# A change to a kernel

A Trainium2 kernel in Tile. Each change is traced through the code before it is run; then its result is given, and at the end why.

## The inputs

From the reference program:

~~~python
kernel_name = 'mk_conv_attn_hybrid_d2_conv_nhwc96_667c4a'
~~~

The reference program's inputs, by name, type and shape:

~~~text
x: float32 [8, 64, 64, 96]
L0_conv_in_proj_w: float32 [384, 96]
L0_conv_conv_w: float32 [192, 1, 3, 3]
L0_conv_conv_b: float32 [192]
L0_conv_x_proj_weight: float32 [4, 38, 192]
L0_conv_dt_projs_weight: float32 [4, 192, 6]
L0_conv_dt_projs_bias: float32 [4, 192]
L0_conv_A_logs: float32 [768, 16]
L0_conv_Ds: float32 [768]
L0_conv_ln_w: float32 [192]
L0_conv_ln_b: float32 [192]
L0_conv_out_proj_w: float32 [96, 192]
L1_attn_Wqkv: float32 [96, 288]
L1_attn_bqkv: float32 [288]
L1_attn_Wff: float32 [96, 96]
L1_attn_bff: float32 [96]
L1_ffn_W1: float32 [384, 96]
L1_ffn_b1: float32 [384]
L1_ffn_W2: float32 [96, 384]
L1_ffn_b2: float32 [96]
~~~

## The kernel

This version passes the check below.

~~~python
from contextlib import ExitStack
from types import SimpleNamespace
import numpy as np
import concourse.bass as bass
from concourse import mybir
from concourse._compat import with_exitstack
F32 = mybir.dt.float32
F16 = mybir.dt.float16
F8 = mybir.dt.float8e5
AF = mybir.ActivationFunctionType
ALU = mybir.AluOpType
PSUM = bass.MemoryType.PSUM
DRAM = bass.MemoryType.DRAM
P = 128
HH = WW = 64
L = HH * WW
DM = 96
DI = 192
HC = 96
NS = 16
NR = 6
ND = 4
NG = 32
HID = 384
NT = L // P
CH = 512
NCH = L // CH
T = 512
NST = L // T
NSTEP = 2 * NST
TB = T // P
G = 3
GC = DI // G
NX = 2 * (NR + 2 * NS) + 1
XB = 2 * NR + 1
XC = XB + 2 * NS
DPT = P // NS
NJ = DI // DPT
TPH = HC // DPT
PIECES = ((0, 0, 0, 64, 0), (1, 0, 64, 96, 0), (1, 1, 0, 32, 32), (2, 1, 32, 96, 0))
DOUBLE = 2 * WW * DI
WIDE = 3 * WW * DI
FEED = "DADADADADAAAPAPA"
@with_exitstack
def hybrid_block(ctx, tc, x, out, w):
    nc = tc.nc
    NB = x.shape[0]
    const = ctx.enter_context(tc.tile_pool(name="const", bufs=1))
    dram = ctx.enter_context(tc.tile_pool(name="dram", bufs=2, space=DRAM))
    k = weights(tc, const, w)
    pool = ctx.enter_context(tc.tile_pool(name="scan", bufs=1))
    psum = ctx.enter_context(tc.tile_pool(name="psum", bufs=1, space=PSUM))
    with tc.manual_schedule():
        k.tables = lambda: nc.scalar.preload_act_table_set("natural_log_exp_and_others")
        run(tc, pool, psum, dram, x, out, k, NB)
def weights(tc, const, w):
    nc = tc.nc
    def tile(name, shape, dtype=F32, pool=const):
        return pool.tile(shape, dtype, tag=name, name=name)
    def load(name, shape, src, dtype=F32, pool=const):
        t = tile(name, shape, dtype, pool)
        nc.sync.dma_start(out=t, in_=src)
        return t
    k = SimpleNamespace()
    k.ident = load("ident", [P, P], w["c_ident"])
    k.group = load("group", [DM, DM], w["c_group"])
    k.heads = load("heads", [DM, DM], w["c_heads"])
    k.last = load("last", [1, DM + 1], w["c_last"])
    k.w_in = load("w_in", [DM, 2 * DI], w["w_in"])
    k.w_kv = load("w_kv", [DM + 1, 2 * DM], w["w_kv"])
    k.w_qT = load("w_qT", [DM, DM + 1], w["w_qT"])
    k.w_ff = load("w_ff", [DM, DM], w["w_ff"])
    k.b_ff = load("b_ff", [1, DM], w["b_ff"])
    k.eps = tile("eps", [P, 1])
    nc.vector.memset(k.eps, 1e-5)
    k.one = tile("one", [P, 1])
    nc.vector.memset(k.one, 1.0)
    k.wf = tile("wf", [DM + 1, 9, DI])
    k.wx = tile("wx", [P, 2, G, NX])
    k.ws = tile("ws", [2 * NR + 1, 2, G, P])
    k.xb = tile("xb", [NX, 1])
    k.a_neg = tile("a_neg", [P, 2, G, NS])
    k.skip = tile("skip", [P, G, P])
    k.w_ln = tile("w_ln", [HC, 2, DM])
    k.b_ln = tile("b_ln", [HC, 2, DM])
    k.w1q = tile("w1q", [DM, HID], F8)
    k.w2q = tile("w2q", [P, 3, DM], F8)
    k.b1q = tile("b1q", [P, 3])
    k.b2q = tile("b2q", [P, 4, DM])
    nc.gpsimd.memset(k.wf, 0.0)
    nc.gpsimd.memset(k.wx, 0.0)
    nc.gpsimd.memset(k.ws, 0.0)
    nc.vector.tensor_copy(k.xb, k.ident[0:NX, 2 * NR : 2 * NR + 1])
    with nc.allow_non_contiguous_dma(reason="weights, once"), tc.tile_pool(
        name="prep", bufs=1
    ) as prep, tc.tile_pool(name="prep2", bufs=2) as prep2, tc.tile_pool(
        name="prepp", bufs=2, space=PSUM
    ) as pp:
        dd = tile("dd", [P, 2, G], pool=prep)
        for d in range(2):
            for g, a, lo, hi, at in PIECES:
                rows = slice(d * GC + at, d * GC + at + hi - lo)
                for first, n, name in ((0, NR, "w_dt"), (XB, NS, "w_b"), (XC, NS, "w_c")):
                    nc.sync.dma_start(
                        out=k.wx[rows, :, g, first + d * n : first + (d + 1) * n], in_=w[name][lo:hi, a, d::2, :]
                    )
                nc.sync.dma_start(out=dd[rows, :, g], in_=w["ds"][lo:hi, a, d::2])
                for q in range(2):
                    bias = w["b_step"][lo:hi, 2 * q + d, a : a + 1].rearrange("i o -> o i")
                    nc.sync.dma_start(out=k.ws[2 * NR : 2 * NR + 1, q, g, rows], in_=bias)
            for q in range(2):
                nc.sync.dma_start(
                    out=k.ws[d * NR : (d + 1) * NR, q, :, d * GC : (d + 1) * GC],
                    in_=w["w_step"][:, 2 * q + d, :].rearrange("r (g i) -> r g i", i=GC),
                )
                logs = w["a_logs"][:, 2 * q + d, :].rearrange("(i n) j -> j i n", n=NS)
                for j in range(NJ):
                    lo = d * GC + j % (GC // DPT) * DPT
                    nc.sync.dma_start(out=k.a_neg[lo : lo + DPT, q, j // (GC // DPT), :], in_=logs[j])
        nc.scalar.activation(k.a_neg, k.a_neg, AF.Exp)
        nc.vector.tensor_scalar(k.a_neg, k.a_neg, -1.0, None, ALU.mult)
        both = tile("both", [P, G], pool=prep)
        nc.vector.tensor_tensor(both, dd[:, 0, :], dd[:, 1, :], ALU.add)
        for g in range(G):
            nc.vector.tensor_scalar(k.skip[:, g, :], k.ident, both[:, g : g + 1], None, ALU.mult)
        conv_w = load("conv_w", [HC, 2, 9], w["conv_w"], pool=prep)
        for a in range(2):
            nc.sync.dma_start(
                out=k.wf[DM : DM + 1, 4, a * HC : (a + 1) * HC], in_=w["conv_b"][:, a : a + 1].rearrange("p o -> o p")
            )
            ps = pp.tile([HC, DM], F32, tag="ps", name="ps")
            nc.tensor.transpose(ps, k.w_in[:, a * HC : (a + 1) * HC], k.ident[:DM, :DM])
            turned = prep2.tile([HC, DM], F32, tag="turned", name="turned")
            nc.vector.tensor_copy(turned, ps)
            for i in range(9):
                tap = prep2.tile([HC, DM], F32, tag="tap", name="tap")
                nc.vector.tensor_scalar(tap, turned, conv_w[:, a, i : i + 1], None, ALU.mult)
                ps = pp.tile([DM, HC], F32, tag="ps", name="ps")
                nc.tensor.transpose(ps, tap, k.ident[:HC, :HC])
                nc.vector.tensor_copy(k.wf[0:DM, i, a * HC : (a + 1) * HC], ps)
        w_out = load("w_out", [HC, 2, DM], w["w_out"], pool=prep)
        ln_w = load("ln_w", [HC, 2], w["ln_w"], pool=prep)
        ln_b = load("ln_b", [HC, 2], w["ln_b"], pool=prep)
        for a in range(2):
            nc.vector.tensor_scalar(k.w_ln[:, a, :], w_out[:, a, :], ln_w[:, a : a + 1], None, ALU.mult)
            nc.vector.tensor_scalar(k.b_ln[:, a, :], w_out[:, a, :], ln_b[:, a : a + 1], None, ALU.mult)
        s = load("w1s", [DM, HID], w["w1"], pool=prep)
        nc.vector.tensor_copy(k.w1q, s, saturate=False)
        s = load("w2s", [P, 3, DM], w["w2"], pool=prep)
        nc.vector.tensor_copy(k.w2q, s, saturate=False)
        s = load("b1s", [P, 3], w["b1"], pool=prep)
        s8 = tile("b1e", [P, 3], F8, prep)
        nc.vector.tensor_copy(s8, s, saturate=False)
        nc.vector.tensor_copy(k.b1q, s8)
        s = tile("b2s", [P, 4, DM], pool=prep)
        nc.sync.dma_start(out=s, in_=w["b2"].unsqueeze(1).to_broadcast([P, 4, DM]))
        s8 = tile("b2e", [P, 4, DM], F8, prep)
        nc.vector.tensor_copy(s8, s, saturate=False)
        nc.vector.tensor_copy(k.b2q, s8)
    return k
def rsqrt(nc, pool, k, v, shape, tag):
    p = shape[0]
    r = pool.tile(shape, F32, tag=tag + "r", name=tag + "r")
    s = pool.tile(shape, F32, tag=tag + "s", name=tag + "s")
    nc.scalar.activation(r, v, AF.Ln, bias=k.eps[:p])
    nc.scalar.activation(r, r, AF.Exp, scale=-0.5)
    yield
    nc.vector.tensor_tensor(s, r, r, ALU.mult)
    nc.vector.scalar_tensor_tensor(s, v, k.eps[:p], s, ALU.add, ALU.mult)
    nc.vector.tensor_scalar(s, s, -0.5, 1.5, ALU.mult, ALU.add)
    nc.vector.tensor_tensor(r, r, s, ALU.mult)
    return r
def front(tc, bank, x, k, at, b):
    nc = tc.nc
    tokens = x[b].rearrange("(t p) c -> p t c", p=P)
    with tc.tile_pool(name=f"f1_{b}", bufs=1) as p1, tc.tile_pool(name=f"f2_{b}", bufs=2) as p2:
        xts = {}
        def fetch(c):
            xts[c % NCH] = p2.tile([P, 4, DM], F32, tag="xt", name="xt")
            nc.sync.dma_start(out=xts[c % NCH], in_=tokens[:, 4 * (c % NCH) : 4 * (c % NCH) + 4, :])
        def turned(c):
            ps = bank([DM, CH], "pt")
            xt = xts.pop(c)
            for i in range(4):
                nc.tensor.transpose(ps[:, i * P : (i + 1) * P], xt[:, i, :], k.ident)
            return ps
        stats = p1.tile([DM, NCH, 6], F32, tag="stats", name="stats")
        fetch(0)
        yield
        for c in range(NCH):
            fetch(c + 1)
            nc.vector.bn_stats(stats[:, c, :], turned(c))
            yield
        mv = p1.tile([DM, 2], F32, tag="mv", name="mv")
        nc.vector.bn_aggr(mv, stats.rearrange("p c s -> p (c s)"))
        yield
        gs = bank([DM, 1], "gs")
        nc.tensor.matmul(gs, k.group, mv[:, 0:1], start=True, stop=True)
        mean = p1.tile([DM, 1], F32, tag="mean", name="mean")
        nc.vector.tensor_copy(mean, gs)
        dev = p1.tile([DM, 1], F32, tag="dev", name="dev")
        nc.vector.tensor_tensor(dev, mv[:, 0:1], mean, ALU.subtract)
        mom = p1.tile([DM, 1], F32, tag="mom", name="mom")
        nc.vector.scalar_tensor_tensor(mom, dev, dev, mv[:, 1:2], ALU.mult, ALU.add)
        yield
        gv = bank([DM, 1], "gv")
        nc.tensor.matmul(gv, k.group, mom, start=True, stop=True)
        var = p1.tile([DM, 1], F32, tag="var", name="var")
        nc.vector.tensor_copy(var, gv)
        yield
        rstd = yield from rsqrt(nc, p1, k, var, [DM, 1], "g")
        shift = p1.tile([DM, 1], F32, tag="shift", name="shift")
        nc.vector.scalar_tensor_tensor(shift, mean, -1.0, rstd, ALU.mult, ALU.mult)
        yield
        xps = [p1.tile([DM + 1, 10, WW + 2], F32, tag=f"xp{i}", name=f"xp{i}") for i in range(3)]
        for xp in xps:
            nc.gpsimd.memset(xp[0:DM], 0.0)
            nc.gpsimd.memset(xp[DM : DM + 1], 1.0)
        yield
        def normed(c):
            xp = xps[c % 3]
            if c + 1 < NCH:
                fetch(c + 1)
            nc.scalar.activation(
                xp[0:DM, 1:9, 1 : WW + 1], turned(c).rearrange("p (h w) -> p h w", w=WW),
                AF.Identity, scale=rstd, bias=shift,
            )
            if c > 0:
                nc.gpsimd.tensor_copy(xps[(c - 1) % 3][0:DM, 9:10, 1 : WW + 1], xp[0:DM, 1:2, 1 : WW + 1])
            if c + 1 < NCH:
                nc.gpsimd.tensor_copy(xps[(c + 1) % 3][0:DM, 0:1, 1 : WW + 1], xp[0:DM, 8:9, 1 : WW + 1])
            else:
                nc.gpsimd.memset(xp[0:DM, 9:10, :], 0.0)
        normed(0)
        yield
        for c in range(NCH):
            if c + 1 < NCH:
                normed(c + 1)
                yield
            xp = xps[c % 3]
            pre = p1.tile([HC, 4, CH], F32, tag="pre", name="pre")
            for a in range(2):
                ps = bank([HC, CH], "pc")
                for i in range(9):
                    dy, dx = i // 3, i % 3
                    nc.tensor.matmul(
                        ps.rearrange("p (h w) -> p h w", w=WW), k.wf[:, i, a * HC : (a + 1) * HC],
                        xp[:, dy : dy + 8, dx : dx + WW], start=(i == 0), stop=(i == 8),
                    )
                    if i < 8:
                        yield
                nc.vector.tensor_copy(pre[:, a, :], ps)
                yield
            for a in range(2):
                ps = bank([HC, CH], "pz")
                nc.tensor.matmul(
                    ps.rearrange("p (h w) -> p h w", w=WW), k.w_in[:, DI + a * HC : DI + (a + 1) * HC],
                    xp[0:DM, 1:9, 1 : WW + 1], start=True, stop=True,
                )
                nc.vector.tensor_copy(pre[:, 2 + a, :], ps)
                yield
            act = p1.tile([HC, 4, CH], F32, tag="act", name="act")
            nc.scalar.activation(act, pre, AF.Silu)
            k.tables()
            nc.sync.dma_start(out=at.gate[:, :, c * CH : (c + 1) * CH], in_=act[:, 2:4, :])
            yield
            rows = p2.tile([P, 4, DI], F32, tag="rows", name="rows")
            for j in range(2):
                ps = bank([P, 2, DI], "pr")
                for i in range(2):
                    n = 2 * j + i
                    for a in range(2):
                        nc.tensor.transpose(
                            ps[:, i, a * HC : (a + 1) * HC], act[:, a, n * P : (n + 1) * P], k.ident[:HC, :HC]
                        )
                nc.scalar.copy(rows[:, 2 * j : 2 * j + 2, :], ps)
                yield
            image = at.image[0 : HH * DOUBLE].rearrange("(n y x) -> y n x", y=2, x=DOUBLE)
            for y in range(2):
                for again in range(2):
                    view = image[y, 4 * c : 4 * c + 4, again * WW * DI : (again + 1) * WW * DI]
                    nc.sync.dma_start(
                        out=view.rearrange("n (x c) -> x n c", c=DI), in_=rows[y * WW : (y + 1) * WW]
                    )
            yield
    with tc.tile_pool(name=f"f3_{b}", bufs=2) as p2:
        uts = {}
        def walk(c):
            ut = uts[c] = p2.tile([P, TB, G, 2, GC], F32, tag="ut", name="ut")
            for d in range(2):
                stride = (2 * WW + 1) * DI if d == 0 else (2 * WW - 1) * DI
                for v in range(2):
                    first = (c * (T // HH) + v + d * WW) * DI
                    view = at.image[first : first + HH * stride].rearrange("(h x) -> h x", x=stride)
                    view = view[:, 0 : TB * 2 * DI].rearrange("h (k x) -> h k x", k=TB)[:, :, 0:DI]
                    for g in range(G):
                        nc.sync.dma_start(
                            out=ut[v * HH : (v + 1) * HH, :, g, d, :], in_=view[:, :, g * GC : (g + 1) * GC]
                        )
        walk(0)
        yield
        for c in range(NST):
            if c + 1 < NST:
                walk(c + 1)
                yield
            ut = uts.pop(c)
            u = p2.tile([P, G, T], F32, tag="u", name="u")
            for g in range(G):
                ps = bank([P, T], "pu")
                for i in range(TB):
                    nc.tensor.transpose(
                        ps[:, i * P : (i + 1) * P], ut[:, i, g].rearrange("p d i -> p (d i)"), k.ident
                    )
                nc.scalar.copy(u[:, g, :], ps)
                yield
            for d in range(2):
                nc.sync.dma_start(
                    out=at.seq[d][:, c * T : (c + 1) * T].rearrange("(g i) t -> i g t", i=GC),
                    in_=u[d * GC : (d + 1) * GC],
                )
            yield
def tail(tc, bank, x, out, k, at, b):
    nc = tc.nc
    tokens = x[b].rearrange("(t p) c -> p t c", p=P)
    def normalise(pool, ps, dst, tag):
        st = pool.tile([P, 4, 6], F32, tag=tag + "st", name=tag + "st")
        mv = pool.tile([P, 4, 2], F32, tag=tag + "mv", name=tag + "mv")
        for i in range(4):
            nc.vector.bn_stats(st[:, i, :], ps[:, i, :])
            nc.vector.bn_aggr(mv[:, i, :], st[:, i, :])
        yield
        r = yield from rsqrt(nc, pool, k, mv[:, :, 1], [P, 4], tag)
        for i in range(4):
            nc.vector.tensor_scalar(dst[:, i, :], ps[:, i, :], mv[:, i, 0:1], r[:, i : i + 1], ALU.subtract, ALU.mult)
        yield
    with tc.tile_pool(name=f"t1_{b}", bufs=1) as p1:
        gram = p1.tile([DM + 1, DM + 1], F32, tag="gram", name="gram")
        with tc.tile_pool(name=f"t2_{b}", bufs=2) as p2:
            got = {}
            def fetch(c):
                s = slice(4 * c, 4 * c + 4)
                ys = [p2.tile([P, 4, DI], F32, tag=f"y{d}", name=f"y{d}") for d in range(2)]
                xc = p2.tile([P, 4, DM], F32, tag="xc", name="xc")
                gate = p2.tile([HC, 2, CH], F32, tag="gate", name="gate")
                for y, src in zip(ys, at.wide):
                    rows = src[0 : HH * WIDE].rearrange("(n y x) -> y n x", y=2, x=WIDE)
                    for v in range(2):
                        view = rows[v, s, WW * DI : 2 * WW * DI].rearrange("n (x c) -> x n c", c=DI)
                        nc.sync.dma_start(out=y[v * WW : (v + 1) * WW], in_=view)
                nc.sync.dma_start(out=xc, in_=tokens[:, s, :])
                nc.sync.dma_start(out=gate, in_=at.gate[:, :, c * CH : (c + 1) * CH])
                got[c] = (ys, xc, gate)
            fetch(0)
            xa = p1.tile([P, 4, DM + 1], F32, tag="xa", name="xa")
            nc.gpsimd.memset(xa, 1.0)
            yield
            for c in range(NCH):
                if c + 1 < NCH:
                    fetch(c + 1)
                    yield
                ys, xc, gate = got.pop(c)
                yn = p1.tile([P, 4, DI], F32, tag="yn", name="yn")
                for j in range(2):
                    ps = bank([P, 2, DI], "ps")
                    for i in range(2):
                        for d in range(2):
                            nc.tensor.matmul(
                                ps[:, i, :], k.ident, ys[d][:, 2 * j + i, :],
                                start=(d == 0), stop=(d == 1), skip_group_check=True,
                            )
                        yield
                    st = p1.tile([P, 2, 6], F32, tag="st", name="st")
                    mv = p1.tile([P, 2, 2], F32, tag="mv", name="mv")
                    for i in range(2):
                        nc.vector.bn_stats(st[:, i, :], ps[:, i, :])
                        nc.vector.bn_aggr(mv[:, i, :], st[:, i, :])
                    yield
                    r = yield from rsqrt(nc, p1, k, mv[:, :, 1], [P, 2], "n")
                    for i in range(2):
                        nc.vector.tensor_scalar(
                            yn[:, 2 * j + i, :], ps[:, i, :], mv[:, i, 0:1], r[:, i : i + 1], ALU.subtract, ALU.mult
                        )
                    yield
                yg = p1.tile([HC, 2, CH], F32, tag="yg", name="yg")
                for a in range(2):
                    ps = bank([HC, CH], "py")
                    for i in range(4):
                        nc.tensor.transpose(ps[:, i * P : (i + 1) * P], yn[:, i, a * HC : (a + 1) * HC], k.ident)
                    nc.vector.tensor_tensor(yg[:, a, :], ps, gate[:, a, :], ALU.mult)
                    yield
                po = bank([P, 4, DM], "po")
                nc.tensor.matmul(
                    po.rearrange("p a c -> p (a c)"), k.ident, xc.rearrange("p a c -> p (a c)"),
                    start=True, stop=False, skip_group_check=True,
                )
                yield
                for i in range(4):
                    tok = slice(i * P, (i + 1) * P)
                    for a in range(2):
                        nc.tensor.matmul(
                            po[:, i, :], yg[:, a, tok], k.w_ln[:, a, :], start=False, stop=False, skip_group_check=True
                        )
                        nc.tensor.matmul(
                            po[:, i, :], gate[:, a, tok], k.b_ln[:, a, :], start=False, stop=(a == 1), skip_group_check=True
                        )
                    if i < 3:
                        yield
                t = p2.tile([P, 4, DM], F32, tag="t", name="t")
                nc.scalar.copy(t, po)
                nc.sync.dma_start(out=at.mid[:, 4 * c : 4 * c + 4, :], in_=t)
                yield from normalise(p1, po, xa[:, :, 0:DM], "a")
                ps = bank([DM + 1, DM + 1], "pg")
                for i in range(4):
                    nc.tensor.matmul(ps, xa[:, i, :], xa[:, i, :], start=(i == 0), stop=(i == 3))
                if c == 0:
                    nc.vector.tensor_copy(gram, ps)
                else:
                    nc.vector.tensor_tensor(gram, gram, ps, ALU.add)
                yield
                ps = bank([DM + 1, CH], "pt")
                for i in range(4):
                    nc.tensor.transpose(ps[:, i * P : (i + 1) * P], xa[:, i, :], k.ident)
                xaT = p2.tile([DM + 1, CH], F32, tag="xaT", name="xaT")
                nc.scalar.copy(xaT, ps)
                nc.sync.dma_start(out=at.turned[:, c * CH : (c + 1) * CH], in_=xaT)
                yield
        def small(shape, name, lhsT, rhs):
            ps = bank(shape, "p" + name)
            nc.tensor.matmul(ps, lhsT, rhs, start=True, stop=True)
            s = p1.tile(shape, F32, tag=name, name=name)
            nc.vector.tensor_copy(s, ps)
            yield
            return s
        gk = yield from small([DM + 1, DM], "gk", gram, k.w_kv[:, 0:DM])
        vk = yield from small([DM, DM], "vk", k.w_kv[:, DM : 2 * DM], gk)
        nc.vector.tensor_tensor(vk, vk, k.heads, ALU.mult)
        yield
        kf = yield from small([DM, DM], "kf", vk, k.w_ff)
        pw = bank([DM + 1, DM], "pw")
        nc.tensor.matmul(pw, k.w_qT, kf, start=True, stop=False)
        nc.tensor.matmul(pw, k.last, k.b_ff, start=False, stop=True)
        w_att = p1.tile([DM + 1, DM], F32, tag="w_att", name="w_att")
        nc.vector.tensor_copy(w_att, pw)
        yield
        with tc.tile_pool(name=f"t3_{b}", bufs=2) as p2:
            def refetch(c):
                xaT = p2.tile([DM + 1, CH], F32, tag="xaT", name="xaT")
                nc.sync.dma_start(out=xaT, in_=at.turned[:, c * CH : (c + 1) * CH])
                t = p2.tile([P, 4, DM], F32, tag="t", name="t")
                nc.sync.dma_start(out=t, in_=at.mid[:, 4 * c : 4 * c + 4, :])
                got[c] = (xaT, t)
            refetch(0)
            yield
            for c in range(NCH):
                if c + 1 < NCH:
                    refetch(c + 1)
                xaT, t = got.pop(c)
                po = bank([P, 4, DM], "po")
                nc.tensor.matmul(
                    po.rearrange("p a c -> p (a c)"), k.ident, t.rearrange("p a c -> p (a c)"),
                    start=True, stop=False, skip_group_check=True,
                )
                yield
                for i in range(4):
                    nc.tensor.matmul(
                        po[:, i, :], xaT[:, i * P : (i + 1) * P], w_att, start=False, stop=True, skip_group_check=True
                    )
                nc.scalar.copy(t, po)
                xf = p2.tile([P, 4, DM], F32, tag="xf", name="xf")
                yield from normalise(p2, po, xf, "f")
                ps = bank([DM, CH], "pq")
                for i in range(4):
                    nc.tensor.transpose(ps[:, i * P : (i + 1) * P], xf[:, i, :], k.ident)
                xq = p2.tile([DM, CH], F8, tag="xq", name="xq")
                nc.vector.tensor_copy(xq, ps, saturate=False)
                yield
                hq = p2.tile([P, 3, CH], F8, tag="hq", name="hq")
                for m in range(3):
                    ph = bank([P, CH], "ph")
                    nc.tensor.matmul(ph, k.w1q[:, m * P : (m + 1) * P], xq, start=True, stop=True)
                    h16 = p2.tile([P, CH], F16, tag="h16", name="h16")
                    nc.scalar.copy(h16, ph)
                    yield
                    nc.vector.tensor_scalar(h16, h16, k.b1q[:, m : m + 1], 0.0, ALU.add, ALU.max)
                    nc.vector.tensor_copy(hq[:, m, :], h16, saturate=False)
                    yield
                po = bank([P, 4, DM], "po")
                for i in range(4):
                    for m in range(3):
                        nc.tensor.matmul(
                            po[:, i, :], hq[:, m, i * P : (i + 1) * P], k.w2q[:, m, :], start=(m == 0), stop=(m == 2)
                        )
                y16 = p2.tile([P, 4, DM], F16, tag="y16", name="y16")
                nc.scalar.copy(y16, po)
                yield
                nc.vector.tensor_tensor(y16, y16, k.b2q, ALU.add)
                nc.vector.tensor_tensor(t, t, y16, ALU.add)
                nc.sync.dma_start(out=out[b].rearrange("(t p) c -> p t c", p=P)[:, 4 * c : 4 * c + 4, :], in_=t)
                yield
def run(tc, pool, psum, dram, x, out, w, NB):
    nc = tc.nc
    steps = [
        (b, q, c) for b in range(NB) for q in range(2) for c in (range(NST) if q == 0 else range(NST - 1, -1, -1))
    ]
    total = len(steps) * NS
    images = {}
    def image(b):
        if b not in images:
            images[b] = SimpleNamespace(
                image=dram.tile([HH * DOUBLE + 256 * DI], F32, tag="image", name=f"image_{b}"),
                gate=dram.tile([HC, 2, L], F32, tag="gate", name=f"gate_{b}"),
                seq=[dram.tile([DI, L], F32, tag=f"seq{d}", name=f"seq{d}_{b}") for d in range(2)],
                wide=[dram.tile([HH * WIDE + 256 * DI], F32, tag=f"wide{d}", name=f"wide{d}_{b}") for d in range(2)],
                part=dram.tile([P, NST, TB * 2 * DI], F32, tag="part", name=f"part_{b}"),
                mid=dram.tile([P, NT, DM], F32, tag="mid", name=f"mid_{b}"),
                turned=dram.tile([DM + 1, L], F32, tag="turned", name=f"turned_{b}"),
            )
        return images[b]
    made, decays, feeds, hs, carry, sums, other = {}, {}, {}, {}, {}, {}, {}
    feed = [psum.tile([P, T], F32, tag=f"feed{g}", name=f"feed{g}") for g in range(G)]
    def aux(shape, name):
        return psum.tile(shape, F32, tag="aux", name=name)
    def prologue(m):
        b, q, c = steps[m]
        sl = slice(c * T, (c + 1) * T)
        def tile(name, shape, bufs=2):
            return pool.tile(shape, F32, tag=name, name=f"{name}_{m}", bufs=bufs)
        u = tile("u", [P, G, T])
        o = made[m] = SimpleNamespace(u=u, c={})
        for d in range(2):
            nc.sync.dma_start(
                out=u[d * GC : (d + 1) * GC], in_=image(b).seq[d][:, sl].rearrange("(g i) t -> i g t", i=GC)
            )
        def products():
            o.x = tile("x", [NX, T])
            o.rows = tile("rows", [P, TB, 2 * NS])
            o.delta = tile("delta", [P, G, T])
            o.crow = dram.tile([2 * NS, T], F32, tag="crow", name=f"crow_{m}", bufs=3)
            ps = aux([NX, T], "px")
            for g in range(G):
                nc.tensor.matmul(ps, w.wx[:, q, g, :], u[:, g, :], start=(g == 0), stop=(g == G - 1))
            nc.scalar.activation(o.x, ps, AF.Identity, bias=w.xb)
            nc.sync.dma_start(out=o.crow, in_=o.x[XC:NX, :])
            o.e = tile("e", [P, G, T], 1)
        def value(g):
            ps = aux([P, T], "pst")
            nc.tensor.matmul(ps, w.ws[:, q, g, :], o.x[0 : 2 * NR + 1, :], start=True, stop=True)
            return ps
        def step(g):
            return lambda: nc.scalar.activation(o.e[:, g, :], value(g), AF.Abs)
        def turned():
            ps = aux([P, TB, NX], "pxt")
            for j in range(TB):
                nc.tensor.transpose(ps[:, j, :], o.x[:, j * P : (j + 1) * P], w.ident[:NX, :NX])
            nc.scalar.copy(o.rows, ps[:, :, XB:XC])
            nc.scalar.activation(o.e, o.e, AF.Exp, scale=-1.0)
            nc.scalar.activation(o.delta, o.e, AF.Ln, bias=w.one)
            o.f = tile("f", [P, G, T], 1)
            nc.gpsimd.tensor_scalar(o.f, o.e, 1.0, 1.0, ALU.mult, ALU.add)
            nc.gpsimd.tensor_scalar(o.f, o.f, -1.0, 1.0, ALU.add, ALU.mult)
        def rest():
            nc.gpsimd.tensor_tensor(o.e, o.e, o.f, ALU.subtract)
        def log():
            nc.gpsimd.tensor_tensor(o.delta, o.delta, o.e, ALU.add)
        def softplus(g):
            return lambda: nc.vector.scalar_tensor_tensor(
                o.delta[:, g, :], value(g), 0.0, o.delta[:, g, :], ALU.max, ALU.add
            )
        def product():
            o.du = tile("du", [P, G, T], 1)
            o.duT = tile("duT", [P, TB * G, P])
            nc.gpsimd.tensor_tensor(o.du, o.delta, u, ALU.mult)
        def turn_du(j):
            def piece():
                ps = aux([P, 4, P], "pdu")
                for i in range(4):
                    n, g = divmod(4 * j + i, G)
                    nc.tensor.transpose(ps[:, i, :], o.du[:, g, n * P : (n + 1) * P], w.ident)
                nc.scalar.copy(o.duT[:, 4 * j : 4 * j + 4, :], ps)
            return piece
        return [
            products, step(0), step(1), step(2), turned, rest, log, None, softplus(0), softplus(1), softplus(2),
            product, None, turn_du(0), turn_du(1), turn_du(2),
        ]
    def fetch(i):
        m, n = divmod(i, NS)
        cc = made[m].c[n] = pool.tile([P, T], F32, tag="cc", name=f"cc_{i}", bufs=4)
        for d in range(2):
            nc.sync.dma_start(
                out=cc[d * GC : (d + 1) * GC], in_=made[m].crow[d * NS + n : d * NS + n + 1, :].to_broadcast([GC, T])
            )
    def decay(i):
        m, n = divmod(i, NS)
        _, q, _ = steps[m]
        decays[i] = pool.tile([P, G, T], F32, tag="decay", name=f"decay_{i}", bufs=3)
        for g in range(G):
            nc.scalar.activation(decays[i][:, g, :], made[m].delta[:, g, :], AF.Exp, scale=w.a_neg[:, q, g, n : n + 1])
    def times_b(i):
        m, n = divmod(i, NS)
        o = made[m]
        f = feeds[i] = pool.tile([P, TB * G, P], F32, tag="feedT", name=f"feedT_{i}", bufs=2)
        if FEED[n] == "D":
            both = o.rows[:, :, n : n + NS + 1 : NS].unsqueeze(3).to_broadcast([P, TB, 2, GC])
            nc.gpsimd.tensor_copy(f[:, 0:TB, :].rearrange("p k (d i) -> p k d i", d=2), both)
            return
        for j in range(TB):
            for d in range(2):
                part = (slice(None), slice(j * G, (j + 1) * G), slice(d * GC, (d + 1) * GC))
                scale = o.rows[:, j, d * NS + n : d * NS + n + 1]
                if FEED[n] == "A":
                    nc.scalar.activation(f[part], o.duT[part], AF.Copy, scale=scale)
                else:
                    nc.gpsimd.tensor_scalar(f[part], o.duT[part], scale, 1.0, ALU.mult, ALU.mult)
    def turn(i, g):
        for j in range(TB):
            block = j if FEED[i % NS] == "D" else j * G + g
            nc.tensor.transpose(feed[g][:, j * P : (j + 1) * P], feeds[i][:, block, :], w.ident)
    def recur(i):
        m, n = divmod(i, NS)
        _, q, _ = steps[m]
        h = hs[i] = pool.tile([P, G, T], F32, tag="h", name=f"h_{i}", bufs=5)
        a = decays.pop(i)
        back = slice(None, None, -1) if q else slice(None)
        def scan(g):
            init = carry[m - 1][:, n, g : g + 1] if m % NST else 0.0
            nc.vector.tensor_tensor_scan(h[:, g, back], a[:, g, back], feed[g][:, back], init, ALU.mult, ALU.add)
        def times(g):
            if FEED[n] == "D":
                nc.vector.tensor_tensor(feed[g], feed[g], made[m].du[:, g, :], ALU.mult)
        times(0)
        times(1)
        scan(0)
        times(2)
        scan(1)
        scan(2)
    def keep(i):
        m, n = divmod(i, NS)
        if n == 0:
            carry[m] = pool.tile([P, NS, G], F32, tag="carry", name=f"carry_{m}", bufs=2)
        nc.scalar.copy(carry[m][:, n, :], hs[i][:, :, 0 if steps[m][1] else T - 1])
    def read(i):
        m, n = divmod(i, NS)
        c = made[m].c.pop(n)
        nc.gpsimd.tensor_tensor(hs[i], hs[i], c.unsqueeze(1).to_broadcast([P, G, T]), ALU.mult)
    def reduce(i, part):
        m, n = divmod(i, NS)
        b, q, c = steps[m]
        if n == 0 and part == 0:
            sums[m] = psum.tile([P, TB * G, P], F32, tag="y", name=f"y_{m}")
            if q:
                other[m] = pool.tile([P, TB * 2 * DI], F32, tag="ys", name=f"y0_{m}")
                nc.sync.dma_start(out=other[m], in_=image(b).part[:, c, :])
        y = sums[m]
        some = range(4 * part, 4 * part + 4)
        for j in some:
            r, g = divmod(j, G)
            nc.tensor.matmul(
                y[:, j, :], hs[i][:, g, r * P : (r + 1) * P], w.ident, is_transpose=True,
                start=(n == 0 and j % 4 == 0), stop=(n == NS - 1), skip_group_check=True,
            )
        if q and n in (1, 2, 3) and part == 2:
            for j in range(4 * (n - 1), 4 * n):
                r, g = divmod(j, G)
                nc.tensor.matmul(
                    y[:, j, :], made[m].u[:, g, r * P : (r + 1) * P], w.skip[:, g, :],
                    start=False, stop=False, skip_group_check=True,
                )
        if q and n in (8, 9, 10) and part == 2:
            j = n - 8
            nc.tensor.matmul(
                y[:, 4 * j : 4 * j + 4, :].rearrange("p a c -> p (a c)"), w.ident,
                other[m][:, j * T : (j + 1) * T], start=False, stop=False, skip_group_check=True,
            )
        if part == 2:
            hs.pop(i)
    def place(m):
        b, q, c = steps[m]
        y = sums.pop(m)
        ys = pool.tile([P, TB * 2 * DI], F32, tag="ys", name=f"ys_{m}")
        if q == 0:
            nc.scalar.copy(ys, y.rearrange("p j c -> p (j c)"))
            nc.sync.dma_start(out=image(b).part[:, c, :], in_=ys)
            return
        rows = ys.rearrange("p (d k c) -> p d k c", d=2, k=TB)
        for d in range(2):
            nc.scalar.copy(
                rows[:, d].rearrange("p k (g i) -> p k g i", i=GC),
                y.rearrange("p (k g) (d i) -> p d k g i", g=G, d=2)[:, d],
            )
            stride = (3 * WW + 1) * DI if d == 0 else (3 * WW - 1) * DI
            for v in range(2):
                for again in range(2):
                    first = (c * (T // HH) + v + (again + d) * WW) * DI
                    view = image(b).wide[d][first : first + HH * stride].rearrange("(h x) -> h x", x=stride)
                    view = view[:, 0 : TB * 2 * DI].rearrange("h (k x) -> h k x", k=TB)[:, :, 0:DI]
                    nc.sync.dma_start(out=view, in_=rows[v * HH : (v + 1) * HH, d])
    turns = [0]
    def banks(tags):
        def bank(shape, name):
            turns[0] += 1
            return psum.tile(shape, F32, tag=tags[turns[0] % len(tags)], name=name)
        return bank
    one = banks(["bg"])
    alone = banks(["bg", "aux"])
    def begin(b, bank):
        return front(tc, bank, x, w, image(b), b)
    def end(b, bank):
        return tail(tc, bank, x, out, w, image(b), b)
    w.tables()
    for _ in begin(0, alone):
        pass
    LAG = 3
    ahead = [prologue(0), prologue(1)]
    for piece in ahead.pop(0):
        if piece:
            piece()
    pieces = ahead.pop(0)
    pieces.pop(0)()
    for i in range(3):
        fetch(i)
    for i in range(2):
        decay(i)
        times_b(i)
    for g in range(G):
        turn(0, g)
    between = None
    PER = NSTEP * NS
    LAST = PER - 26
    counts = dict(front=FRONT, tail=TAIL)
    def small_steps(b):
        if b > 0:
            yield from end(b - 1, one)
        if b + 1 < NB:
            yield from begin(b + 1, one)
    for i in range(total + LAG + 1):
        m, n = divmod(i, NS)
        slots = 0
        if i < total:
            b, at = divmod(i, PER)
            if at == 6:
                between = small_steps(b)
                left = (TAIL if b > 0 else 0) + (FRONT if b + 1 < NB else 0)
            if at >= 6 and between is not None:
                slots = -(-left // max(1, LAST - at)) if at < LAST else 1 << 20
            if n == NS - 1:
                pieces = ahead.pop(0) if ahead else []
            if n == NS // 2 and m + 2 < len(steps):
                ahead.append(prologue(m + 2))
            if i + 3 < total:
                fetch(i + 3)
            if i > 0:
                keep(i - 1)
            if i + 2 < total:
                decay(i + 2)
                times_b(i + 2)
            recur(i)
        elif i - 1 < total:
            keep(i - 1)
        def small():
            nonlocal slots, left, between
            if slots > 0 and between is not None:
                slots -= 1
                left -= 1
                if next(between, 0) == 0:
                    between = None
        if i < total and pieces:
            piece = pieces.pop(0)
            if piece:
                piece()
        small()
        for part in range(3):
            if i + 1 < total:
                turn(i + 1, part)
            if 0 <= i - LAG < total:
                reduce(i - LAG, part)
            if part == 1:
                small()
        while slots > 0 and between is not None:
            small()
        if 0 <= i - LAG < total and (i - LAG) % NS == NS - 1:
            place((i - LAG) // NS)
        if 0 <= i - 1 < total:
            read(i - 1)
        if i < total:
            feeds.pop(i, None)
    for _ in end(NB - 1, alone):
        pass
FRONT = 260
TAIL = 260
def _constants():
    p = np.arange(P)
    c = np.arange(HC)
    j = np.arange(TPH)
    of = j[:, None] * DPT + p[None, :] // NS
    spread = (c[:, None, None] == of[None]).astype(np.float32)
    gather = np.ascontiguousarray((of.T[:, :, None] == c[None, None, :]).astype(np.float32))
    per = DM // NG
    group = (c[:, None] // per == c[None, :] // per).astype(np.float32) / np.float32(per)
    hd = DM // 6
    heads = (c[:, None] // hd == c[None, :] // hd).astype(np.float32) * np.float32(hd**-0.5)
    last = np.zeros((1, DM + 1), np.float32)
    last[0, DM] = 1.0
    return {
        "c_ident": np.eye(P, dtype=np.float32), "c_spread": spread, "c_gather": gather,
        "c_group": group, "c_heads": heads, "c_last": last,
    }
def _laid_out(v):
    cuts = np.cumsum([NR, NS])
    xp = v["L0_conv_x_proj_weight"]
    dt, wb, wc = (
        s.reshape(ND, -1, 2, HC).transpose(3, 2, 0, 1) for s in np.split(xp, cuts, axis=1)
    )
    qkv, bqkv = v["L1_attn_Wqkv"], v["L1_attn_bqkv"]
    aug = np.concatenate([qkv, bqkv[None, :]], axis=0)
    return {
        "w_in": v["L0_conv_in_proj_w"].T,
        "conv_w": v["L0_conv_conv_w"].reshape(2, HC, 9).transpose(1, 0, 2),
        "conv_b": v["L0_conv_conv_b"].reshape(2, HC).T,
        "w_dt": dt,
        "w_b": wb,
        "w_c": wc,
        "w_step": v["L0_conv_dt_projs_weight"].transpose(2, 0, 1),
        "b_step": v["L0_conv_dt_projs_bias"].reshape(ND, 2, HC).transpose(2, 0, 1),
        "a_logs": v["L0_conv_A_logs"].reshape(ND, NJ, P).transpose(2, 0, 1),
        "ds": v["L0_conv_Ds"].reshape(ND, 2, HC).transpose(2, 1, 0),
        "ln_w": v["L0_conv_ln_w"].reshape(2, HC).T,
        "ln_b": v["L0_conv_ln_b"].reshape(2, HC).T,
        "w_out": v["L0_conv_out_proj_w"].T.reshape(2, HC, DM).transpose(1, 0, 2),
        "w_qT": aug[:, 0:DM].T,
        "w_kv": aug[:, DM:],
        "w_ff": v["L1_attn_Wff"],
        "b_ff": v["L1_attn_bff"].reshape(1, DM),
        "w1": v["L1_ffn_W1"].T,
        "b1": v["L1_ffn_b1"].reshape(3, P).T,
        "w2": v["L1_ffn_W2"].T.reshape(3, P, DM).transpose(1, 0, 2),
        "b2": v["L1_ffn_b2"].reshape(1, DM),
    }
def kernel(**inputs):
    import concourse.bacc as bacc
    import concourse.tile as tile
    from concourse.bass_utils import run_bass_kernel_spmd
    v = {name: np.asarray(a) for name, a in inputs.items()}
    nb = v["x"].shape[0]
    arrays = {"x": v["x"].reshape(nb, L, DM), **_laid_out(v), **_constants()}
    arrays = {name: np.ascontiguousarray(a) for name, a in arrays.items()}
    nc = bacc.Bacc("TRN2", target_bir_lowering=False, num_devices=1)
    args = {
        name: nc.dram_tensor(f"in_{name}", a.shape, mybir.dt.from_np(a.dtype), kind="ExternalInput").ap()
        for name, a in arrays.items()
    }
    out = nc.dram_tensor("out", (nb, L, DM), F32, kind="ExternalOutput").ap()
    with tile.TileContext(nc) as tc:
        hybrid_block(tc, args["x"], out, args)
    r = run_bass_kernel_spmd(nc, [{f"in_{name}": a for name, a in arrays.items()}], core_ids=[0])
    return r.results[0]["out"].reshape(nb, HH, WW, DM)
~~~

## The check

Each version is built for the chip and then run in the instruction-level simulator with its race detector on. The run must end, and the outputs must be finite and agree with the reference within bounds. A version can fail by a data race, a semaphore race, a deadlock, NaN or inf, wrong values, a read of memory that it has not written, or a refusal by the build. The simulator fills memory that was never written with NaN and refuses most reads of bytes that still belong to an earlier tile. Tile gives a tile its slot at its first write; tiles of one tag take their slots in the order in which the code first writes them, while other ready work may be reordered; a deadlock over slots is found when the kernel is built.

## Change 1, to the kernel above

~~~diff
--- before.py
+++ after.py
@@ -785,8 +785,8 @@
             feeds.pop(i, None)
     for _ in end(NB - 1, alone):
         pass
-FRONT = 260
-TAIL = 260
+FRONT = 255
+TAIL = 286
 def _constants():
     p = np.arange(P)
     c = np.arange(HC)
~~~

### Trace

1. The diff has one hunk. `FRONT` goes from 260 to 255 and `TAIL` from 260 to 286. No tile, pool tag, shape, PSUM bank or semaphore is named. The users are `counts = dict(front=FRONT, tail=TAIL)`, which nothing printed reads, and `left = (TAIL if b > 0 else 0) + (FRONT if b + 1 < NB else 0)`. Both names are module globals, bound before `kernel` is called.

2. What does `left` steer? Only `slots = -(-left // max(1, LAST - at)) if at < LAST else 1 << 20`, the number of `next(between, 0)` calls per scan step. NST = 8, NSTEP = 16, PER = 256, LAST = 230. The generator's own order does not change; its place among the scan instructions does.

3. Count of yields in `front`. Opening: 1 fetch, 8 statistics, then mv, mom, var, rsqrt, shift, memset and `normed(0)`, giving 16. Main loop: 7 for `normed(c + 1)`, and per chunk 2*(8+1) + 2 + 1 + 2 + 1 = 24, so 199. The walk: 1 + 7 + 8*4 = 40. Total 255, equal to the new `FRONT`.

4. Count in `tail`. First part: 1 + 7 + 8*(10 + 2 + 1 + 3 + 3 + 1 + 1) = 176. The small matrices: 3 + 1 + 1 = 5. Last part: 1 + 8*(1 + 3 + 1 + 6 + 1 + 1) = 105. Total 286, equal to the new `TAIL`. The constants now state the true lengths.

5. First trips, b = 0 with a next image: at 6, ceil(255/224) = 2 calls; before, ceil(260/224) = 2. The rate falls to 1 after 31 steps instead of 36. Middle image: ceil(541/224) = 3, and 520 also gave 3. Last image: 286 starts at 2 and falls to 1 after 62 steps.

6. Could the generator be left unfinished, since exact counts bring `left` to 0 with it suspended at its last yield? At 229 the divisor is 1, so `slots` equals `left`, which reaches 0. At 230 `slots` is 1<<20; `small()` calls `next` once more, gets 0 and sets `between = None`. A yield is None, and `None == 0` is false, so no early stop occurs. The `while slots > 0 and between is not None` line ends. Only the pool exit remained for that call.

7. Is `seq` of the next image written before the scan reads it? Step m = 16 is prepared when m = 14, n = 8, which is at = 232: `ahead.append(prologue(m + 2))`, whose DMA is issued there. All front DMAs are emitted by 229 and the drain at 230 precedes 232. Tile tracks the DRAM write and read and adds the wait. This closes.

8. Does the tail start too early? It reads `at.wide` of b - 1, last written by `place` at i - 3 = 255, so at = 2 of image b. `small_steps` is made at at = 6. This point does not involve the changed constants.

9. DRAM tiles: `begin(b + 1)` first writes `image` and `gate` of b + 1; the old ones are those of b - 1. `yield from end(b - 1, one)` comes entirely before it, so the last readers of those of b - 1 precede the new writer at any pacing. `wide` of b is written in the second half of image b; it and `wide` of b - 1 are two different tiles. No slot wait points forward in program order.

10. PSUM: can a background bank remain open over a moved scan instruction and be shared? feed0..2 take 3 banks, `y` is 12*128*4 = 6 KiB per partition, 3 banks, `aux` and `bg` one each: 8. Within the loop both generators use `one = banks(["bg"])`; scan pieces use `aux`. An accumulation such as `start=(i == 0), stop=(i == 8)`, spread over yields, has its own bank, so a foreign `start` cannot clear its written bits. The `turns` counter picks among one tag, so its value is irrelevant.

11. ScalarE tables: Silu moves relative to the scan's Exp and Ln. `nc.scalar.activation(act, pre, AF.Silu)` and `k.tables()` stand in one step with no yield between, so the wanted set is requested again before any scan activation. The Trainium skill warns that a function absent from the active set gives silent garbage, which is normally prevented by a load placed before every activation that needs one.

12. `f1_1` opens at at = 6 either way, and the last new `scan` tag, `ys`, appears in `place(0)` at i = 18, long before the front passes its 215th step and swaps `f1` for `f3`. Pool nesting at first allocations is therefore unchanged. No tile grows.

13. Engine-order cycles: `tc.manual_schedule()` keeps written order, and each background instruction consumes what earlier text made. Moving whole steps creates no wait on later text.

14. Finding: the change alters pacing only. The riskiest moved access is the prologue's read of the next image's `seq`, closed by the full drain at LAST = 230 before at = 232. The forecast is a pass.

Verdict before the run: it passes the check (chance of passing: 96 in 100).

### Result

The version deadlocked.

~~~text
DeadlockException: Deadlock detected!
Tile cc_369_22180 (needed by I-22181, InstDMACopy from kernel.py::589) is waiting for a slot of tag 'cc' of pool 'scan' (bufs=4); all of that tag's slots are held by cc_365_21932, cc_366_21997, cc_367_22053, cc_368_22113.
If the tiles on a line above must be live at the same time, raise bufs= for their tag or give some of them another tag.
  line 852, in kernel: with tile.TileContext(nc) as tc:
~~~

## Trying a fix

Tag `cc` has four slots, all held by `cc_365` to `cc_368`. At i = 366, `fetch(i + 3)` wants `cc_369` before `read(i - 1)` frees `cc_365`. That forward wait blocks SP. Here at = 110; with `TAIL` = 286 and `FRONT` = 255, 301 background steps precede it (93 threes, 11 twos), so steps 302 and 303 share the trip: front's `normed(0)` and `normed(1)`. The first's `fetch(1)` queues on SP behind `cc_369`; the second's transposes need that `xt`, its activation needs them, and its `nc.gpsimd.tensor_copy` stands before `read(365)`. The cycle closes. The old 520 paired 301-302 and 303-304. A repair must remove the forward wait; issuing the fetch after the read does so without depending on pacing or taking another slot.

~~~diff
--- before.py
+++ after.py
@@ -747,6 +747,4 @@
             if n == NS // 2 and m + 2 < len(steps):
                 ahead.append(prologue(m + 2))
-            if i + 3 < total:
-                fetch(i + 3)
             if i > 0:
                 keep(i - 1)
@@ -782,4 +780,6 @@
         if 0 <= i - 1 < total:
             read(i - 1)
+        if i + 3 < total:
+            fetch(i + 3)
         if i < total:
             feeds.pop(i, None)
~~~

Each `cc` fetch now follows the read that frees its slot, so SP never waits on later text and background pairing cannot close this cycle. Iteration 0 takes the fourth slot; afterwards four tiles are live. The `crow` row is written well before, and `cc` of i + 3 is read at i + 4. Memory totals stay equal, and both constants remain as changed. The small risk is a second forward wait, hidden so far, on another tag. Chance of passing: 93 in 100.

The patched version passed the check.

The run confirms that the cycle is gone with both constants as changed; the patched version was not run on a chip. The patch cures the fault, since each fetch now follows the read that frees its slot. It gives up issuing `cc` before the trip's other work. "A repair must remove the forward wait" is too strong: keeping `normed(0)` and `normed(1)` in different trips would also break this cycle.

## Why change 1 failed

The rule follows from in-order queues: nothing that the releasing read waits for, on its own engine or through another, may need a DMA written after the slot-waiting one on that queue. Before the change only the pairing of calls protected these lines: the two front steps fell in different trips. That a third image exists (NB ≥ 3) is given by the shape of `x`, [8, 64, 64, 96].

On a chip. The build stops while the instructions are being ordered, so no program exists and nothing reaches a chip.

The trace in hindsight. Step 9 says "No slot wait points forward in program order", which is false. Step 13's "creates no wait on later text" is true of the moved steps themselves, but it does not rule out a cycle over a wait that is already there. Step 9 had checked DRAM tags alone and never visited `cc`. Its forward wait was already in the passing kernel, so a change of pacing could close a cycle over it.

Step 5 stopped at "ceil(541/224) = 3, and 520 also gave 3" for the middle image. The drop to two calls moves from after 72 trips to after 93, which changes the pairing of calls. The yield counts in steps 3 and 4 recount correctly and were enough to find the pair.

In step 14, "alters pacing only" was true but did not make the change safe, and the riskiest moved access was not the prologue's read of `seq` but the gpsimd copy in `normed(1)`.

To carry over. When a change moves interleaved work under a manual schedule, list each slot wait whose releasing use is written later, and check that nothing which that use waits for, on its own engine or through another, needs a later instruction on the waiting queue. Recount the pairing of calls after every change of rate, not only at the start.
